# A change to a kernel

A Trainium2 kernel in raw Bass. Each change is traced through the code before it is run; then its result is given, and at the end why.

## The inputs

From the reference program:

~~~python
kernel_name = 'mk_pixart_seq_d2_seqx_r8_73e909'
~~~

The reference program's inputs, by name, type and shape:

~~~text
x: float32 [2, 512, 128]
ctx_1024: float32 [2, 77, 128]
cond_1024: float32 [2, 128]
L0_xcond_ln1_g: float32 [128]
L0_xcond_ln1_b: float32 [128]
L0_xcond_aff1_w: float32 [128, 256]
L0_xcond_aff1_b: float32 [256]
L0_xcond_ln2_g: float32 [128]
L0_xcond_ln2_b: float32 [128]
L0_xcond_aff2_w: float32 [128, 256]
L0_xcond_aff2_b: float32 [256]
L0_xcond_sa_qw: float32 [128, 128]
L0_xcond_sa_qb: float32 [128]
L0_xcond_sa_kw: float32 [128, 128]
L0_xcond_sa_kb: float32 [128]
L0_xcond_sa_vw: float32 [128, 128]
L0_xcond_sa_vb: float32 [128]
L0_xcond_sa_ow: float32 [128, 128]
L0_xcond_sa_ob: float32 [128]
L0_xcond_ca_qw: float32 [128, 128]
L0_xcond_ca_qb: float32 [128]
L0_xcond_ca_kw: float32 [128, 128]
L0_xcond_ca_kb: float32 [128]
L0_xcond_ca_vw: float32 [128, 128]
L0_xcond_ca_vb: float32 [128]
L0_xcond_ca_ow: float32 [128, 128]
L0_xcond_ca_ob: float32 [128]
L0_xcond_ffn_w1: float32 [128, 512]
L0_xcond_ffn_b1: float32 [512]
L0_xcond_ffn_w2: float32 [512, 128]
L0_xcond_ffn_b2: float32 [128]
L1_xcond_ln_gamma: float32 [128]
L1_xcond_ln_beta: float32 [128]
L1_xcond_Wq: float32 [128, 128]
L1_xcond_Wk: float32 [128, 128]
L1_xcond_Wv: float32 [128, 128]
L1_xcond_router_W: float32 [384, 3]
L1_xcond_router_b: float32 [3]
L1_xcond_e_w1: float32 [3, 384, 256]
L1_xcond_e_b1: float32 [3, 256]
L1_xcond_e_w2: float32 [3, 256, 128]
L1_xcond_e_b2: float32 [3, 128]
L1_xcond_gate_w1: float32 [384, 128]
L1_xcond_gate_b1: float32 [128]
L1_xcond_gate_w2: float32 [128, 128]
L1_xcond_gate_b2: float32 [128]
L1_xcond_out_w: float32 [128, 128]
L1_xcond_out_b: float32 [128]
~~~

## The kernel

This version passes the check below. Parts that the changes do not touch are left out, as marked.

~~~python
from contextlib import ExitStack
import concourse.bass as bass
from concourse import mybir
F32 = mybir.dt.float32
BF16 = mybir.dt.bfloat16
ALU = mybir.AluOpType
ACT = mybir.ActivationFunctionType
AX = mybir.AxisListType
B, L, D = 2, 512, 128
H, DH = 16, 8
LC = 77
DFF = 512
P = 128
QT = L // P
E, RH = 3, 256
RC = RH // P
NE = E * RC + 1
NF = DFF // P
EPS = 1e-5
SCALE = 1.0 / (DH ** 0.5)
SCALE1 = D ** -0.5
HEADS = 4
GROUPS = H // HEADS
PARTS = 3
Q_RUNS = [(0, 0, 3), (3, 1, 2), (5, 2, 1)]
K_RUNS = [(5, None, 1), (3, None, 2), (0, None, 3)]
STACK_DMAS = 16 * 3
STRIP_DMAS = 16 * 2
STACK = 6 * DH
STRIP = 64
VECTORS = [("ln1_g", 1), ("ln1_b", 1), ("aff1_b", 2), ("ln2_g", 1), ("ln2_b", 1), ("aff2_b", 2),
           ("sa_qb", 1), ("sa_kb", 1), ("sa_vb", 1), ("sa_ob", 1), ("ca_qb", 1), ("ca_kb", 1),
           ("ca_vb", 1), ("ca_ob", 1), ("ffn_b1", DFF // P), ("ffn_b2", 1), ("ln_gamma", 1),
           ("ln_beta", 1), ("e_b1", E * RC), ("gate_b1", 1), ("e_b2", E),
           ("cond", B)]
EARLY = [("vec", sum(n for _, n in VECTORS)), ("aff1_w", 2 * D), ("sa_qw", D), ("sa_kw", D),
         ("sa_vw", D)]
LATE = [("ctxT", B * LC), ("ca_kw", D), ("ca_vw", D), ("Wk", D), ("WqT", D), ("Wv", D),
        ("sa_ow", D), ("ca_qw", D), ("ca_ow", D), ("aff2_w", 2 * D), ("ffn_w1", DFF),
        ("ffn_w2", DFF), ("router_W", 3 * E), ("e_w1", 3 * E * RH), ("e_w2", E * RC * D),
        ("gate_w1", 3 * D), ("gate_w2", D), ("out_w", D)]
def places(fields):
    at, out = 0, {}
    for name, n in fields:
        out[name] = at
        at += n
    return out, at
VEC_AT, _ = places(VECTORS)
EARLY_AT, EARLY_N = places(EARLY)
LATE_AT, LATE_N = places(LATE)
SELF, CROSS = 0, 1
TWO_ONES = 1 + 0x3F80 / 2 ** 23
EVENTS = (4 * QT, 4)
OPENING = 2
LEAD = 8
BLOCKS = [(kind, k) for k in range(H // 4) for kind in ("q", "k")]
BUILT = H // 4
FIRST = 4
K_SLOTS = (0, 1, 2, 0, 1, 0)
Q_SLOTS = (0, 0, 0, 1, 1, 2)
ROUND = (0, 1, "M", "M", 2, "V", 3, "M", "M")
WITH_V = ROUND.index("V")
RING = GROUPS
HIDDEN_RING = (3, 6)
CHUNKS = (NE - 1,) + tuple(range(NE - 1))
def plan():
    steps = []
    units = [(kind, b, g) for kind in (SELF, CROSS) for b in range(B) for g in range(GROUPS)]
    rounds = [(u, kt) for u in units for kt in range(QT if u[0] == SELF else 1)]
    todo = [(u, e) for u in units for e in range(EVENTS[u[0]])]
    due = {}
    reach = 2 * GROUPS
    def maxima(last_unit):
        if todo and units.index(todo[0][0]) < last_unit:
            u, e = todo.pop(0)
            steps.append(("maxima", u, e))
            if e == EVENTS[u[0]] - 1:
                steps.append(("split",) + u)
    def put(n, place, step):
        due.setdefault((n, place), []).append(step)
    fill = [("turn_in",), ("block", 4), ("block", 5), ("block", 6), ("block", 7), ("early_v", 0)]
    later = [("early_q",), ("early_k",), ("early_v", 1)]
    steps.append(("stack0",))
    maxima(1)
    for n in range(EVENTS[SELF] - 1):
        maxima(1)
        if n % 2 and fill:
            steps.append(fill.pop(0))
    maxima(2)
    maxima(2)
    steps.append(later.pop(0))
    steps.append(("mrows",) + units[0])
    for n in range(LEAD - 2):
        maxima(2)
        if n % 2 == 0 and later:
            steps.append(later.pop(0))
    steps.append(("stack1",))
    put(0, len(ROUND) - 1, ("ctx_k",))
    put(1, len(ROUND) - 1, ("ctx_v",))
    put(1, len(ROUND) - 1, ("stack_x",))
    put(3, 0, ("strips_q1",))
    put(7, 0, ("strips_k1",))
    for n, step in ((3, "small_ln"), (4, "small_hidden"), (7, "small_router")):
        put(n, len(ROUND) - 1, (step,))
    put(11, 0, ("strips_x",))
    for n in range(3):
        put(11 + n, len(ROUND) - 1, ("fold", n))
    for n, (unit, kt) in enumerate(rounds):
        kind, b, g = unit
        at = units.index(unit)
        last = kt == (QT if kind == SELF else 1) - 1
        if unit == (CROSS, 1, 0):
            steps.append(("values",) + rounds[n - 1] + (n - 1,))
            chain = [step for where in sorted(due) for step in due[where] if step[0] != "reach"]
            due.clear()
            gather, natural, normalise, turn, project, residual = chain
            def group_maxima():
                for _ in range(EVENTS[CROSS]):
                    maxima(len(units))
            steps.extend([gather, ("xblock", 0), ("xblock", 1), natural, normalise, ("xblock", 2)])
            group_maxima()
            steps.extend([turn, ("xblock", 3)])
            group_maxima()
            steps.extend([project, residual, ("xblock", 4), ("mrows", CROSS, 1, 0), ("xblock", 5), ("norm", 0, 0)])
            group_maxima()
            steps.extend([("mrows", CROSS, 1, 1), ("xblock", 6), ("xblock", 7), ("norm_back", 0, 0)])
            group_maxima()
            for c in range(NF):
                steps.append(("ffn1", 0, c))
                if c < 2:
                    steps.append(("mrows", CROSS, 1, GROUPS - 2 + c))
            for c in range(NF):
                put(n + c // 2, WITH_V - 1 + 2 * (c % 2), ("ffn2", 0, c))
            put(n + 2, 0, ("norm", 1, 0))
            put(n + 3, len(ROUND) - 1, ("norm_back", 1, 0))
        if kind == SELF and kt == 2 and units[at + 1][0] == SELF:
            put(n, WITH_V + 2, ("mrows",) + units[at + 1])
        if unit == (SELF, 1, GROUPS - 1):
            put(n, WITH_V + 2, ("mrows", CROSS, 0, kt))
        if last and g % 2 == 1:
            r = g // 2
            put(n + 1, WITH_V + 1, ("gather", kind, b, r))
            put(n + 2, 0 if kind == SELF else WITH_V + 1, ("natural", kind, b, r))
            put(n + 2, 1 if kind == SELF else WITH_V + 2, ("normalise", kind, b, r))
            if r == 1:
                put(n + 2, WITH_V + 2, ("turn", kind, b))
                put(n + 3, WITH_V - 1, ("project", kind, b))
                put(n + 3, WITH_V, ("residual", kind, b))
                if kind == SELF:
                    put(n + 3, len(ROUND) - 1, ("queries", b))
                    put(n + 4, 1, ("rests", b))
                    put(n + 5, len(ROUND) - 1, ("reach", (3 + b) * GROUPS))
                    if b == 0:
                        put(n + 7, len(ROUND) - 1, ("strips_q",))
        for place, token in enumerate(ROUND):
            for step in due.pop((n, place), []):
                if step[0] == "reach":
                    reach = step[1]
                else:
                    steps.append(step)
            if token == "M":
                maxima(reach)
            elif token == "V" and n and unit != (CROSS, 1, 0):
                steps.append(("values",) + rounds[n - 1] + (n - 1,))
            elif token == "V":
                pass
            else:
                steps.append(("scores", unit, kt, n, token))
                steps.append(("exps", unit, kt, n, token))
# ... lines 170 to 188 left out
def hidden(b, first, end):
    return [(half, b, c) for c in range(first, end) for half in ("hidden_x", "hidden_ev")]
def counts(steps):
    seen, out = {}, []
    for s in steps:
        k = s[0]
        out.append(seen.get(k, 0))
        seen[k] = out[-1] + 1
    return out
def block_program(nc, x_nat, x_T, early, late, router_b, rows, out):
    steps = plan()
    nth = counts(steps)
    TURNS = {"mrows": "mT_out", "natural": "o_out", "turn": "oT_out", "project": "x_out",
             "queries": "rest_qx", "ctx_k": "kxf_out", "ctx_v": "v1_out", "small_ln": "ln_copied",
             "small_hidden": "hidden_copied", "small_router": "router_copied", "fold": "fold_out"}
    bank_reader, before = [], ("v_out", 2)
# ... lines 205 to 208 left out
        elif st[0] in TURNS:
# ... lines 210 to 220 left out
    ROUNDS = sum(s[0] == "scores" for s in steps) // HEADS
    CROSS_1 = ROUNDS - GROUPS
    split_nth = {s[1:]: nth[i] for i, s in enumerate(steps) if s[0] == "split"}
    mrows_nth = {s[1:]: nth[i] for i, s in enumerate(steps) if s[0] == "mrows"}
    queries_nth = {s[1]: nth[i] for i, s in enumerate(steps) if s[0] == "queries"}
    with ExitStack() as ctx:
        def sb(name, shape, dt=F32):
            return ctx.enter_context(nc.sbuf_tensor(name, shape, dt))
        def psum(name, shape, dt=F32):
            return ctx.enter_context(nc.psum_tensor(name, shape, dt))
        def sem(name):
            return ctx.enter_context(nc.semaphore(name))
# ... lines 233 to 251 left out
        QS = sb("QS", [P, B, H // 2, L], BF16)
        KS = sb("KS", [P, B, H // 2, L], BF16)
        QX = sb("QX", [P, B, H // 2, L], BF16)
        KX = sb("KX", [P, H // 2, B * LC], BF16)
# ... lines 256 to 265 left out
        VS = sb("VS", [P, B * QT, H, 32])
        VX = sb("VX", [LC, B, H, 32])
        PT = sb("PT", [P, 2, HEADS, L])
# ... lines 269 to 272 left out
        U = sb("U", [P, 2, L])
        rden = sb("rden", [P, 2, QT, 8])
        O = sb("O", [P, QT, D])
        OT = sb("OT", [P, L])
        csa = sb("csa", [P, 2])
        kT1 = sb("kT1", [P, B * LC])
        kfold = sb("kfold", [P, B * LC])
        v1 = sb("v1", [LC, B, D])
        hbias = sb("hbias", [P, E * RC + 1, B])
        rbias = sb("rbias", [P, B, E])
        hT = VS[:, :, :, :].rearrange("p (b a) h c -> p b (a h c)", b=B).rearrange("p b (f t) -> p b f t", t=L)
        s1 = sb("s1", [P, B, QT, LC])
        mx1 = sb("mx1", [P, B, QT])
        sum1 = sb("sum1", [P, B, QT])
        rec1 = sb("rec1", [P, B, QT])
        p1T = sb("p1T", [LC, B, L])
        evT = sb("evT", [P, B, L])
        lg = sb("lg", [P, B, QT, E])
        rmx = sb("rmx", [P, B, QT])
        rsum = sb("rsum", [P, B, QT])
        rrec = sb("rrec", [P, B, QT])
        ehf = [w[:, :, :, :].rearrange("p b k t -> p (b k t)").bitcast(F32) for w in (QS, KS)]
        acc = PT[:, 0, 0:2, :]
        gT = PT[:, 0, 2:4, :]
        y = PT[:, 1, 0:2, :]
        S = psum("S", [P, 3, 512])
        ST = psum("ST", [P, 3, 512])
        UP = psum("UP", [P, 512])
        MB = psum("MB", [P, 512])
        MB16 = MB[:, :].bitcast(BF16)
        def bank(b, i):
            n = 4 * b + i
            if n < 4:
                return ST[:, n, :] if n < 3 else S[:, 2, :]
            return [S[:, 0, :], S[:, 1, :], UP[:, :], MB[:, :]][n - 4]
        def block_bank(n):
            if n < FIRST:
                return [ST[:, 2, :], S[:, 2, :], ST[:, 0, :], MB[:, :]][n]
            return [ST[:, 1, :], ST[:, 2, :], ST[:, 0, :]][(n - FIRST) % 3]
        def mlp_bank(b, c):
            return S[:, c % 2, :] if b == 0 else bank(b, c)
        def mlp_out_bank(b):
            return S[:, 0, :] if b == 0 else bank(b, 3)
        def eh(b, c):
            return ehf[b][:, c * L:(c + 1) * L]
        def norm_bank(site, b, i):
            return S[:, i, :] if (site, b) == (1, 0) else bank(b, i)
        def hidden_bank(b, c):
            if b == 0:
                return bank(0, c % HIDDEN_RING[0])
            return [bank(1, 0), bank(1, 1), bank(0, 2), bank(0, 3), bank(0, 0), bank(0, 1)][c % HIDDEN_RING[1]]
        def expert_bank(b, e):
            return [bank(0, 3), bank(0, 1), bank(0, 2)][e] if b == 0 else [bank(1, 3), bank(1, 1), bank(0, 2)][e]
        def gate_bank(b):
            return bank(0, 3) if b == 0 else bank(1, 2)
        scr_q = nc.dram_tensor("scr_q", [B + 1, 6, P, L], BF16, kind="Internal").ap()
        scr_k = nc.dram_tensor("scr_k", [B, 6, P, L], BF16, kind="Internal").ap()
        scr_kx = nc.dram_tensor("scr_kx", [6, P, B * LC], BF16, kind="Internal").ap()
        def ve(name, i=0, n=1):
            at = EARLY_AT["vec"] + VEC_AT[name] + i
            return w_early[:, at:at + n]
        def we(name, i=0, n=D):
            at = EARLY_AT[name] + i * D
            return w_early[:, at:at + n]
        def wl(name, i=0, n=D):
            at = LATE_AT[name] + i * D
            return w_late[:, at:at + n]
        names = """ld_x0 ld_x1 ld_early ld_xT ld_late ld_small ident16_set ident_set consts ones_set vs_set late_set zeros_set
            selq_zero selk_zero selq_set selk_set kones_set
            aff_ready aff_out stats_out rstd_in rstd_out bn_out normed_out normT_ready xnT_out0 xnT_out1
            q_ready k_ready v_ready q1_out k1_out v_out q2_out k2_out rest_q rest_k q3_out k3_out
            block_ready block_act block_dve qf_ready qf_out split1
            stack_q0 stack_k0 strips_0 stack_q1 stack_k1 stack_qx0 stack_kx strips_1 strips_qx0 xblock_ready xblock_act
            ctx_ready ctx_v_ready kxf_out split_x strips_kx vx_out kT1_out v1_out
            ln_ready hidden_ready router_ready ln_copied hidden_copied router_copied
            mod_step mod2_step mod2_out small_out
            s_ready max_out mp1 mp2 mparts mrows_ready mT_out mrows_in0 mrows_in1
            st_ready exp_out u_ready u_out nat_ready rden_out o_out turn_ready oT_out
            proj_ready x_out qx_ready qx1_out qxf_out split_qx rest_qx qx2_out qx3_out
            n_ready n_stats n_aggr n_var n_rstd n_normed nT_ready nT_out0 nT_out1
            f_ready f_out f2_ready x3_out l_s_ready l_max l_sub l_exp l_sum l_rec l_p l_pT l_pT_out
            l_ev l_ev_out r_ready r_lg r_mx r_sub r_exp r_sum r_rec r_p
            fold_ready fold_out x3_nat a0_step a0_out
            e_ready e_out gate_ready gate_sum gate_out expert_ready acc_step acc_out t_out y_out
            stored""".split()
        s = {n: sem(n) for n in names}
        block = ctx.enter_context(nc.Block())
        def stack(eng, scr, dense, runs, done, parts):
            for at, first, times in runs:
                name, n = parts[times - 1 if first is None else first]
                eng.wait_ge(s[name], n)
                if first is None:
                    src = dense[:, 0:times, :]
                else:
                    src = dense[:, first:first + 1, :].to_broadcast([P, times, dense.shape[2]])
                eng.dma_start(scr[at:at + times].rearrange("i p t -> p i t"), src).then_inc(done, 16)
        def strips(eng, dst, scr, done, k0=0):
            for q in range(2):
                src = scr[:, 64 * q:64 * q + 64, :].rearrange("i (d k) t -> i d k t", d=DH)
                eng.dma_start(dst[STRIP * q:STRIP * q + STACK, k0:, :].rearrange("p k t -> p (k t)"),
                              src[:, :, k0:, :].rearrange("i d k t -> i d (k t)")).then_inc(done, 16)
        @block.sync
        def _(sp):
            sp.dma_start(xn[:, 0:QT, :], x_nat[:, 0:QT, :]).then_inc(s["ld_x0"], 16)
            sp.dma_start(w_early[:, :], early).then_inc(s["ld_early"], 16)
            sp.dma_start(xn[:, QT:B * QT, :], x_nat[:, QT:B * QT, :]).then_inc(s["ld_x1"], 16)
            sp.dma_start(w_late[:, :], late).then_inc(s["ld_late"], 16)
            sp.dma_start(xT[:, :, :], x_T).then_inc(s["ld_xT"], 16)
            sp.dma_start(rb_row[:, :], router_b).then_inc(s["ld_small"], 16)
            sp.dma_start(wide_rows[:, :, :], rows).then_inc(s["ld_small"], 16)
            for i, step in enumerate(steps):
                if step[0] == "mrows":
                    kind, b, g = step[1:]
                    n = nth[i]
                    sp.wait_ge(s["mT_out"], n + 1)
                    dst = QS if kind == SELF else QX
                    for q in range(2):
                        row = STRIP * q + STACK
                        sp.dma_start(dst[row:row + PARTS, b, 2 * g:2 * g + 2, :],
                                     mT[2 * PARTS * q:2 * PARTS * (q + 1), n % 2, :]
                                     ).then_inc(s[f"mrows_in{n % 2}"], 16)
                elif step[0] == "stack1":
                    stack(sp, scr_q[1], part1[:, 0, :, :], Q_RUNS, s["stack_q1"], [("split1", x) for x in (1, 3, 4)])
                    stack(sp, scr_k[1], part1[:, 1, :, :], K_RUNS, s["stack_k1"], [("split1", x) for x in (5, 7, 8)])
                elif step[0] == "strips_q1":
                    sp.wait_ge(s["stack_q1"], STACK_DMAS)
                    strips(sp, QS[:, 1, :, :], scr_q[1], s["strips_1"])
                elif step[0] == "strips_k1":
                    sp.wait_ge(s["late_set"], 1)
                    sp.wait_ge(s["stack_k1"], STACK_DMAS)
                    strips(sp, KS[:, 1, :, :], scr_k[1], s["strips_1"])
                elif step[0] == "stack_x":
                    stack(sp, scr_kx, partx[:, :, :], K_RUNS, s["stack_kx"], [("split_x", x) for x in (1, 3, 4)])
                elif step[0] == "strips_x":
                    sp.wait_ge(s["ones_set"], 2)
                    sp.wait_ge(s["stack_kx"], STACK_DMAS)
                    strips(sp, KX[:, :, :], scr_kx, s["strips_kx"])
            for b in range(B):
                for half in range(2):
                    sp.wait_ge(s["y_out"], 2 * b + half + 1)
                    sp.dma_start(out[b, half * L // 2:(half + 1) * L // 2, :].rearrange("(t p) d -> p t d", p=P),
                                 y[:, b, half * L // 2:(half + 1) * L // 2].rearrange("p (t d) -> p t d", d=D)
                                 ).then_inc(s["stored"], 16)
            sp.wait_ge(s["stored"], 2 * 16 * B)
        @block.gpsimd
        def _(pool):
            g = nc.gpsimd
            def select_ones(t, n, sem, pattern):
                pool.wait_ge(s["zeros_set"], n)
                g.affine_select(out=t, in_=t, compare_op=ALU.not_equal, fill=1.0, base=0, pattern=pattern,
                                channel_multiplier=1).then_inc(sem, 1)
            g.memset(ident16[:, :], 0.0).then_inc(s["zeros_set"], 1)
            select_ones(ident16[:, :], 1, s["ident16_set"], [[-1, P]])
            g.memset(selk[:, :, :, :].bitcast(F32), 0.0).then_inc(s["selk_zero"], 1)
            g.memset(ident[:, :], 0.0).then_inc(s["zeros_set"], 1)
            select_ones(ident[:, :], 2, s["ident_set"], [[-1, P]])
            g.memset(half[:, :], -0.5).then_inc(s["zeros_set"], 1)
            def ones_columns(t, sem):
                v = t.rearrange("p a (r s j) c -> p (a r) s j c", s=2, j=HEADS)
                for sl in range(2):
                    g.memset(v[:, :, sl, :, 16 * sl + DH], 1.0).then_inc(sem, 1)
            pool.wait_ge(s["zeros_set"], 3)
            for b in range(B):
                pool.wait_ge(s["rstd_in"], b + 1)
                g.tensor_tensor(rstd[:, b * QT:(b + 1) * QT], rstd[:, b * QT:(b + 1) * QT],
                                half[:, b * QT:(b + 1) * QT], ALU.pow).then_inc(s["rstd_out"], 1)
            g.memset(ones_row[:, :], 1.0).then_inc(s["consts"], 1)
            def parts_of(full, dense, sem, n):
                g.tensor_copy(dense[:, 0, :], full).then_inc(sem, 1)
                pool.wait_ge(sem, n + 1)
                g.tensor_tensor(full, full, dense[:, 0, :], ALU.subtract).then_inc(sem, 1)
                pool.wait_ge(sem, n + 2)
                g.tensor_copy(dense[:, 1, :], full).then_inc(sem, 1)
                pool.wait_ge(sem, n + 3)
                g.tensor_tensor(dense[:, 2, :], full, dense[:, 1, :], ALU.subtract).then_inc(sem, 1)
            for i, step in enumerate(steps):
                if step[0] == "split":
                    n = nth[i]
                    sl = n % RING
                    k, b, grp = step[1:]
                    pool.wait_ge(s["max_out"], event_at[(k, b, grp), EVENTS[k] - 1] + 1)
                    if n >= RING:
                        pool.wait_ge(s["mrows_ready"], n - RING + 1)
                    g.tensor_copy(mpart[:, sl, :, :, 0, :], negm[:, sl, :, :, :]).then_inc(s["mp1"], 1)
                    pool.wait_ge(s["mp1"], 2 * n + 1)
                    g.tensor_tensor(mrest[:, sl, :, :, :], negm[:, sl, :, :, :], mpart[:, sl, :, :, 0, :], ALU.subtract).then_inc(s["mp1"], 1)
                    pool.wait_ge(s["mp1"], 2 * n + 2)
                    g.tensor_copy(mpart[:, sl, :, :, 1, :], mrest[:, sl, :, :, :]).then_inc(s["mp2"], 1)
                    pool.wait_ge(s["mp2"], n + 1)
                    g.tensor_tensor(mpart[:, sl, :, :, 2, :], mrest[:, sl, :, :, :], mpart[:, sl, :, :, 1, :], ALU.subtract).then_inc(s["mparts"], 1)
                elif step[0] == "stack0":
                    stack(g, scr_q[0], part[:, 0, :, :], Q_RUNS, s["stack_q0"], [(x, 1) for x in ("q1_out", "q2_out", "q3_out")])
                    stack(g, scr_k[0], part[:, 1, :, :], K_RUNS, s["stack_k0"], [(x, 1) for x in ("k1_out", "k2_out", "k3_out")])
                    g.memset(KS[:, 0, BUILT:, :].bitcast(F32), TWO_ONES).then_inc(s["ones_set"], 1)
                    g.memset(KX[:, :, :].bitcast(F32), TWO_ONES).then_inc(s["ones_set"], 1)
                    g.memset(VS[:, 0:QT, :, :], 0.0).then_inc(s["vs_set"], 1)
                    pool.wait_ge(s["vs_set"], 1)
                    ones_columns(VS[:, 0:QT, :, :], s["vs_set"])
                    pool.wait_ge(s["ones_set"], 1)
                    pool.wait_ge(s["stack_q0"], STACK_DMAS)
                    strips(g, QS[:, 0, :, :], scr_q[0], s["strips_0"], BUILT)
                    pool.wait_ge(s["stack_k0"], STACK_DMAS)
                    strips(g, KS[:, 0, :, :], scr_k[0], s["strips_0"], BUILT)
                    g.memset(VS[:, QT:, :, :], 0.0).then_inc(s["vs_set"], 1)
                    g.memset(KS[:, 1, :, :].bitcast(F32), TWO_ONES).then_inc(s["late_set"], 1)
                    g.memset(VX[:, :, :, :], 0.0).then_inc(s["late_set"], 1)
                    pool.wait_ge(s["vs_set"], 4)
                    ones_columns(VS[:, QT:, :, :], s["vs_set"])
                    pool.wait_ge(s["late_set"], 2)
                    ones_columns(VX[:, :, :, :], s["late_set"])
                elif step[0] in ("early_q", "early_k"):
                    j = int(step[0] == "early_k")
                    pool.wait_ge(s["qf_out"], j + 1)
                    parts_of(qkf[:, j, :], part1[:, j, :, :], s["split1"], 4 * j)
                elif step == ("queries", 0):
                    pool.wait_ge(s["qxf_out"], 1)
                    parts_of(rest[:, 0, :], part[:, 0, :, :], s["split_qx"], 0)
                    stack(g, scr_q[B], part[:, 0, :, :], Q_RUNS, s["stack_qx0"], [("split_qx", x) for x in (1, 3, 4)])
                elif step[0] == "strips_q":
                    m = mrows_nth[SELF, 1, 2]
                    pool.wait_ge(s[f"mrows_in{m % 2}"], 32 * (m // 2 + 1))
                    pool.wait_ge(s["stack_qx0"], STACK_DMAS)
                    strips(g, QX[:, 0, :, :], scr_q[B], s["strips_qx0"])
                elif step[0] == "ctx_k":
                    pool.wait_ge(s["kxf_out"], 1)
                    parts_of(restx[:, :], partx[:, :, :], s["split_x"], 0)
                elif step[0] == "small_router":
                    pool.wait_ge(s["router_copied"], 1)
                    for j in range(2):
                        last = g.tensor_scalar(aff[:, 1, j, :], smalls[:, B * j:B * j + B], ve("aff2_b", j), None, ALU.add)
                    last.then_inc(s["mod2_step"], 1)
                    pool.wait_ge(s["mod2_step"], 1)
                    g.tensor_scalar(lnA[:, 1, :], aff[:, 1, 0, :], ve("ln2_g"), None, ALU.mult)
                    g.tensor_scalar(lnB[:, 1, :], aff[:, 1, 0, :], ve("ln2_b"), None, ALU.mult).then_inc(s["mod2_step"], 1)
                    pool.wait_ge(s["mod2_step"], 2)
                    g.tensor_tensor(lnB[:, 1, :], lnB[:, 1, :], aff[:, 1, 1, :], ALU.add).then_inc(s["mod2_out"], 1)
                    at = 2 * B
                    g.tensor_tensor(csa[:, 0:1], smalls[:, at:at + 1], ve("sa_ob"), ALU.add)
                    g.tensor_tensor(csa[:, 1:2], smalls[:, at + 1:at + 2], ve("ca_ob"), ALU.add)
                    at += 2
                    for b in range(B):
                        hp = smalls[:, at:at + B * NE].rearrange("p (c b) -> p c b", b=B)
                        g.tensor_tensor(hbias[:, 0:NE - 1, b], hp[:, 0:NE - 1, b], ve("e_b1", 0, NE - 1), ALU.add)
                        g.tensor_tensor(hbias[:, NE - 1:NE, b], hp[:, NE - 1:NE, b], ve("gate_b1"), ALU.add)
                    at += B * NE
                    g.tensor_copy(rbias[:, :, :], smalls[:, at:at + B * E].rearrange("p (b e) -> p b e", b=B)).then_inc(s["small_out"], 1)
                elif step[0] == "norm":
                    b = step[2]
                    pool.wait_ge(s["n_var"], nth[i] + 1)
                    g.tensor_tensor(rstd[:, b * QT:(b + 1) * QT], rstd[:, b * QT:(b + 1) * QT],
                                    half[:, b * QT:(b + 1) * QT], ALU.pow).then_inc(s["n_rstd"], 1)
        @block.tensor
        def _(pe):
            mm = nc.tensor.matmul
            pe.wait_ge(s["ld_early"], 16)
            cond = ve("cond", 0, B)
            for i in range(2):
                last = mm(MB[:, B * i:B * i + B], we("aff1_w", i), cond, start=True, stop=True)
            last.then_inc(s["aff_ready"], 1)
            pe.wait_ge(s["ident16_set"], 1)
            pe.wait_ge(s["ident_set"], 1)
            wide = ident16[:, :].unsqueeze(1).to_broadcast([P, QT, P])
            def warm():
                for _ in range(OPENING):
                    mm(UP[:, :], ident16[:, :], wide, start=True, stop=True)
            warm()
            def turn_in(b, dst):
                for t in range(QT):
                    pe.wait_ge(s["normed_out"], b * QT + t + 1)
                    last = nc.tensor.transpose(dst[:, t * P:(t + 1) * P], normed[:, b * QT + t, :], ident[:, :])
                last.then_inc(s["normT_ready"], 1)
            def project_v(b, dst):
                for t in range(QT):
                    last = mm(dst[:, t * P:(t + 1) * P], xnT[:, b, t * P:(t + 1) * P], we("sa_vw"), start=True, stop=True)
                last.then_inc(s["v_ready"], 1)
            turn_in(0, ST[:, 0, :])
            warm()
            pe.wait_ge(s["xnT_out0"], 1)
            mm(S[:, 0, :], we("sa_qw"), xnT[:, 0, :], start=True, stop=True).then_inc(s["q_ready"], 1)
            mm(S[:, 1, :], we("sa_kw"), xnT[:, 0, :], start=True, stop=True).then_inc(s["k_ready"], 1)
            def block_part(n, p):
                kind, k = BLOCKS[n]
                sel, j = (selq, 0) if kind == "q" else (selk, 1)
                return mm(block_bank(n), sel[:, p, k, :], part[:, j, p, :], start=(p == 0), stop=(p == PARTS - 1))
            pe.wait_ge(s["selq_set"], 6)
            pe.wait_ge(s["selk_set"], 6)
            pe.wait_ge(s["mod_step"], 1)
            for p, (qs, ks) in enumerate((("q1_out", "k1_out"), ("q2_out", "k2_out"), ("q3_out", "k3_out"))):
                for j, done in enumerate((qs, ks)):
                    pe.wait_ge(s[done], 1)
                    for n in range(j, FIRST, 2):
                        last = block_part(n, p)
                        if p == PARTS - 1:
                            last.then_inc(s["block_ready"], 1)
            def maxima(unit, e):
                kind, b, g = unit
                n = event_at[unit, e]
                if n < 3:
                    pe.wait_ge(*((s["rest_q"], 1), (s["rest_k"], 1), (s["block_dve"], 1))[n])
                if kind == SELF and b == 0 and g >= GROUPS // 2:
                    pe.wait_ge(s["strips_0"], 2 * STRIP_DMAS)
                elif kind == SELF and b == 0:
                    pe.wait_ge(s["block_dve"], 1)
                    pe.wait_ge(s["block_act"], 4 * g + 2 * (e // 2 % 2) + 1)
                elif kind == SELF:
                    pe.wait_ge(s["strips_1"], 2 * STRIP_DMAS)
                elif b == 0:
                    pe.wait_ge(s["strips_qx0"], STRIP_DMAS)
                    pe.wait_ge(s["strips_kx"], STRIP_DMAS)
                else:
                    pe.wait_ge(s["xblock_act"], g + 1)
                    pe.wait_ge(s["max_out"], event_at["xblock", 2 * g + 1] + 1)
                if n >= 3:
                    pe.wait_ge(s["max_out"], n - 2)
                p = e % 2
                r = slice(STRIP * p, STRIP * p + STACK)
                if kind == SELF:
                    i, jj = e // 4, e // 2 % 2
                    last = mm(S[:, n % 3, :], QS[r, b, 2 * g + jj, i * P:(i + 1) * P],
                              KS[r, b, 2 * g + jj, :], start=True, stop=True)
                else:
                    for t in range(2):
                        for jj in range(2):
                            q0 = (2 * (e // 2) + t) * P
                            last = mm(S[:, n % 3, (2 * t + jj) * LC:(2 * t + jj + 1) * LC],
                                      QX[r, b, 2 * g + jj, q0:q0 + P], KX[r, 2 * g + jj, b * LC:(b + 1) * LC],
                                      start=True, stop=True)
                last.then_inc(s["s_ready"], 1)
            def scores(unit, kt, n, j):
                kind, b, g = unit
                if n == 0:
                    pe.wait_ge(s["block_act"], len(BLOCKS) - 1)
                if n == CROSS_1:
                    pe.wait_ge(s["xblock_act"], GROUPS)
                m = mrows_nth[unit]
                pe.wait_ge(s[f"mrows_in{m % 2}"], 32 * (m // 2 + 1))
                k = HEADS * n + j
                if k >= 3:
                    pe.wait_ge(s["exp_out"], k - 2)
                r = slice(STRIP * (j % 2), STRIP * (j % 2) + STACK + PARTS)
                block = 2 * g + j // 2
                if kind == SELF:
                    mm(ST[:, k % 3, :], KS[r, b, block, kt * P:(kt + 1) * P], QS[r, b, block, :],
                       start=True, stop=True).then_inc(s["st_ready"], 1)
                else:
                    mm(ST[0:LC, k % 3, :], KX[r, block, b * LC:(b + 1) * LC], QX[r, b, block, :],
                       start=True, stop=True).then_inc(s["st_ready"], 1)
            def values(unit, kt, n):
                kind, b, g = unit
                nk = QT if kind == SELF else 1
                first = g % 2 == 0 and kt == 0
                final = g % 2 == 1 and kt == nk - 1
                w = (kind * B + b) * 2 + g // 2
                if first:
                    if w:
                        pe.wait_ge(s["u_out"], w)
                    else:
                        pe.wait_ge(s["v_out"], 2 * B)
                    if kind == CROSS:
                        pe.wait_ge(s["vx_out"], 2)
                        if b == 1:
                            pe.wait_ge(s["xblock_act"], GROUPS)
                pe.wait_ge(s["exp_out"], HEADS * (n + 1))
                for j in range(HEADS):
                    h = HEADS * g + j
                    if kind == SELF:
                        last = mm(UP[32 * j:32 * j + 32, :], VS[:, b * QT + kt, h, :], PT[:, n % 2, j, :],
                                  start=first, stop=final)
                    else:
                        last = mm(UP[32 * j:32 * j + 32, :], VX[:, b, h, :], PT[0:LC, n % 2, j, :],
                                  start=first, stop=final)
                last.then_inc(s["u_ready"], 1)
            for i, step in enumerate(steps):
                kind = step[0]
                if kind in TURNS:
# ... lines 648 to 663 left out
                elif kind == "xblock":
                    k = step[1]
                    if k % 2:
                        n = event_at[step]
                        pe.wait_ge(s["max_out"], n - 2)
                        dst, done = S[:, n % 3, :], "s_ready"
                    else:
                        dst, done = (ST[:, 2, :], UP[:, :])[k // 2 % 2], "xblock_ready"
                        if k == 0:
                            pe.wait_ge(s["exp_out"], HEADS * CROSS_1)
                        elif k == 2:
                            pe.wait_ge(s["u_out"], 3 * B)
                        else:
                            pe.wait_ge(s["xblock_act"], k // 2 - 1)
                    for p, out in enumerate(("qx1_out", "qx2_out", "qx3_out")):
                        if k == 0:
                            pe.wait_ge(s[out], 1)
                        last = mm(dst, selq[:, p, k, :], part[:, 0, p, :], start=(p == 0), stop=(p == PARTS - 1))
                    last.then_inc(s[done], 1)
                elif kind == "turn_in":
                    turn_in(1, UP[:, :])
# ... lines 685 to 855 left out
        def _(act):
            a = nc.scalar.activation
            def first_part(ps, bias, dense, out_sem):
                a(dense, ps, ACT.Identity, bias=bias).then_inc(out_sem, 1)
# ... lines 860 to 867 left out
            def values_out(b, ps):
                act.wait_ge(s["v_ready"], b + 1)
                act.wait_ge(s["vs_set"], 3 * b + 3)
                dst = VS[:, b * QT:(b + 1) * QT, :, :].rearrange("p a (r s j) c -> p (a r) s j c", s=2, j=HEADS)
                src = ps.rearrange("p (ar s j d) -> p ar s j d", s=2, j=HEADS, d=DH)
                for sl in range(2):
                    nc.scalar.copy(dst[:, :, sl, :, 16 * sl:16 * sl + DH], src[:, :, sl, :, :]).then_inc(s["v_out"], 1)
            act.wait_ge(s["q_ready"], 1)
            first_part(S[:, 0, :], ve("sa_qb"), part[:, 0, 0, :], s["q1_out"])
# ... lines 877 to 882 left out
            def block_out(n, ready):
                kind, k = BLOCKS[n]
                act.wait_ge(s["block_ready"], ready)
                if kind == "q":
                    a(QS[:, 0, k, :], block_bank(n), ACT.Identity).then_inc(s["block_act"], 1)
                else:
                    a(KS[:, 0, k, :], block_bank(n), ACT.Identity, bias=kones[:, :]).then_inc(s["block_act"], 1)
            block_out(0, 1)
            block_out(2, 2)
            act.wait_ge(s["kones_set"], 1)
            block_out(3, 4)
            for i, step in enumerate(steps):
# ... lines 895 to 905 left out
                elif kind == "xblock" and step[1] % 2 == 0:
                    k = step[1]
                    act.wait_ge(s["xblock_ready"], k // 2 + 1)
                    nc.scalar.copy(QX[:, 1, k, :], ST[:, 2, :] if k // 2 % 2 == 0 else UP[:, :]).then_inc(s["xblock_act"], 1)
                elif kind == "turn_in":
                    act.wait_ge(s["normT_ready"], 2)
# ... lines 912 to 923 left out
                elif kind == "ctx_v":
                    act.wait_ge(s["ctx_v_ready"], 1)
                    act.wait_ge(s["late_set"], 4)
                    dst = VX[:, :, :, :].rearrange("p a (r s j) c -> p (a r) s j c", s=2, j=HEADS)
                    src = MB[0:LC, 0:B * D].rearrange("p (ar s j d) -> p ar s j d", s=2, j=HEADS, d=DH)
                    for sl in range(2):
                        nc.scalar.copy(dst[:, :, sl, :, 16 * sl:16 * sl + DH], src[:, :, sl, :, :]).then_inc(s["vx_out"], 1)
                    nc.scalar.copy(v1[:, :, :], MB[0:LC, B * D:2 * B * D].rearrange("p (b d) -> p b d", b=B)).then_inc(s["v1_out"], 1)
                elif kind == "small_ln":
# ... lines 933 to 959 left out
                elif kind == "queries":
# ... lines 961 to 964 left out
                    else:
                        act.wait_ge(s["stack_qx0"], STACK_DMAS)
                        first_part(MB[:, :], ve("ca_qb"), part[:, 0, 0, :], s["qx1_out"])
                elif kind == "norm_back":
# ... lines 969 to 1014 left out
        def _(dve):
# ... lines 1016 to 1019 left out
            for slot, p in enumerate(Q_SLOTS):
                v.tensor_copy(slot_of(selq, p, slot), dense_columns(ident16)).then_inc(s["selq_set"], 1)
            v.tensor_reduce(kones[:, :], ident16[:, :].rearrange("p (q c) -> p q c", q=2)[:, :, STACK:STACK + PARTS],
                            AX.XY, ALU.add).then_inc(s["kones_set"], 1)
            def moments_in(b):
                dve.wait_ge(s[f"ld_x{b}"], 16)
                for t in range(b * QT, (b + 1) * QT):
                    v.bn_stats(stats[:, t, :], xn[:, t, :]).then_inc(s["bn_out"], 1)
                for t in range(b * QT, (b + 1) * QT):
                    dve.wait_ge(s["bn_out"], t + 1)
                    last = v.bn_aggr(mv[:, t, :], stats[:, t, :])
                last.then_inc(s["stats_out"], 1)
                dve.wait_ge(s["stats_out"], b + 1)
                v.tensor_scalar(rstd[:, b * QT:(b + 1) * QT], mv[:, b * QT:(b + 1) * QT, 1], EPS, None, ALU.add).then_inc(s["rstd_in"], 1)
            def normalise_in(b):
                dve.wait_ge(s["rstd_out"], b + 1)
                for t in range(b * QT, (b + 1) * QT):
                    v.tensor_scalar(normed[:, t, :], xn[:, t, :], mv[:, t, 0:1], rstd[:, t:t + 1],
                                    ALU.subtract, ALU.mult).then_inc(s["normed_out"], 1)
# ... lines 1039 to 1043 left out
            def later_parts(ps, bias, dense, rem, n, outs):
                first, r, second, third = [s[x] for x in outs]
                dve.wait_ge(first, n)
                v.scalar_tensor_tensor(rem, ps, bias, dense[:, 0, :], ALU.add, ALU.subtract).then_inc(r, 1)
                dve.wait_ge(r, n)
                v.tensor_copy(dense[:, 1, :], rem).then_inc(second, 1)
                dve.wait_ge(second, n)
                v.tensor_tensor(dense[:, 2, :], rem, dense[:, 1, :], ALU.subtract).then_inc(third, 1)
# ... lines 1052 to 1060 left out
            dve.wait_ge(s["kones_set"], 1)
            v.tensor_scalar(KS[:, 0, 0, :], block_bank(1), kones[:, :], None, ALU.add).then_inc(s["block_dve"], 1)
            for i, step in enumerate(steps):
                kind = step[0]
# ... lines 1065 to 1077 left out
                elif kind == "xblock" and step[1] % 2:
                    n = event_at[step]
                    dve.wait_ge(s["s_ready"], n + 1)
                    v.tensor_copy(QX[:, 1, step[1], :], S[:, n % 3, :]).then_inc(s["max_out"], 1)
                elif kind == "normalise":
                    n = nth[i]
# ... lines 1084 to 1120 left out
                elif kind == "norm_back":
# ... lines 1122 to 1125 left out
                    for t in range(QT):
                        k = b * QT + t
                        src = xn[:, k, :] if site else norm_bank(site, b, 0)[:, t * P:(t + 1) * P]
                        last = v.tensor_scalar(normed[:, k, :], src, mv[:, k, 0:1],
                                               rstd[:, k:k + 1], ALU.subtract, ALU.mult)
                    last.then_inc(s["n_normed"], 1)
# ... lines 1132 to 1208 left out
def e_w1(wl, c, part):
    if c == E * RC:
        return wl("gate_w1", part)
    return wl("e_w1", (part * E + c // RC) * RC + c % RC)
def router_w(w_late, part):
    at = LATE_AT["router_W"] + part * E
    return w_late[:, at:at + E]
def slot_of(sel, p, slot):
    return sel[:, p, :, :].rearrange("p k (q c) -> p k q c", q=2)[:, :, :, slot * DH:(slot + 1) * DH]
def dense_columns(ident16):
    return ident16[:, :].rearrange("p (q d k) -> p k q d", q=2, d=DH)
def last_round(steps, gather):
    _, kind, b, r = gather
    return max(s[3] for s in steps if s[0] == "values" and s[1] == (kind, b, 2 * r + 1))
def modulation(dve, v, s, aff, lnA, lnB, ps, ve, site, bias, g, bb, out_sem):
    for i in range(2):
        last = v.tensor_scalar(aff[:, site, i, :], ps[:, B * i:B * i + B], ve(bias, i), None, ALU.add)
    last.then_inc(s["mod_step"], 1)
    dve.wait_ge(s["mod_step"], 2 * site + 1)
    v.tensor_scalar(lnA[:, site, :], aff[:, site, 0, :], ve(g), None, ALU.mult)
    v.tensor_scalar(lnB[:, site, :], aff[:, site, 0, :], ve(bb), None, ALU.mult).then_inc(s["mod_step"], 1)
    dve.wait_ge(s["mod_step"], 2 * site + 2)
    v.tensor_tensor(lnB[:, site, :], lnB[:, site, :], aff[:, site, 1, :], ALU.add).then_inc(out_sem, 1)
def kernel(**inputs):
# ... lines 1233 to 1237 left out
    for k in ("sa_q", "sa_k", "ca_q", "ca_k"):
        a[k + "w"], a[k + "b"] = a[k + "w"][:, dense], a[k + "b"][dense]
    order = np.array([8 * q + 2 * g + jj for g in range(GROUPS) for jj in range(2) for q in range(2)])
    order = (order[:, None] * DH + np.arange(DH)).reshape(-1)
    for k in ("sa", "ca"):
        a[k + "_vw"], a[k + "_vb"], a[k + "_ow"] = a[k + "_vw"][:, order], a[k + "_vb"][order], a[k + "_ow"][order]
    def wide(w):
        n = w.shape[0] // P
        return w.reshape(n, P, -1).transpose(1, 0, 2).reshape(P, -1)
# ... lines 1247 to 1261 left out
    args = [nc.dram_tensor(k, v.shape, mybir.dt.from_np(v.dtype), kind="ExternalInput").ap() for k, v in feeds.items()]
    out = nc.dram_tensor("out_T", (B, L, D), F32, kind="ExternalOutput").ap()
# ... lines 1264 to 1267 left out
~~~

## The check

Each version is built for the chip and then run in the instruction-level simulator with its race detector on. The run must end, and the outputs must be finite and agree with the reference within bounds. A version can fail by a data race, a semaphore race, a deadlock, NaN or inf, wrong values, a read of memory that it has not written, or a refusal by the build. The simulator fills memory that was never written with NaN and refuses most reads of bytes that still belong to an earlier tile.

## Change 1, to the kernel above

~~~diff
--- before.py
+++ after.py
@@ -98,8 +98,8 @@
     put(0, len(ROUND) - 1, ("ctx_k",))
     put(1, len(ROUND) - 1, ("ctx_v",))
     put(1, len(ROUND) - 1, ("stack_x",))
-    put(3, 0, ("strips_q1",))
-    put(7, 0, ("strips_k1",))
+    put(3, 0, ("strips1", 0))
+    put(7, 0, ("strips1", 1))
     for n, step in ((3, "small_ln"), (4, "small_hidden"), (7, "small_router")):
         put(n, len(ROUND) - 1, (step,))
     put(11, 0, ("strips_x",))
@@ -366,11 +366,11 @@
                 else:
                     src = dense[:, first:first + 1, :].to_broadcast([P, times, dense.shape[2]])
                 eng.dma_start(scr[at:at + times].rearrange("i p t -> p i t"), src).then_inc(done, 16)
-        def strips(eng, dst, scr, done, k0=0):
+        def strips(eng, dst, scr, done, k0=0, k1=H // 2):
             for q in range(2):
                 src = scr[:, 64 * q:64 * q + 64, :].rearrange("i (d k) t -> i d k t", d=DH)
-                eng.dma_start(dst[STRIP * q:STRIP * q + STACK, k0:, :].rearrange("p k t -> p (k t)"),
-                              src[:, :, k0:, :].rearrange("i d k t -> i d (k t)")).then_inc(done, 16)
+                eng.dma_start(dst[STRIP * q:STRIP * q + STACK, k0:k1, :].rearrange("p k t -> p (k t)"),
+                              src[:, :, k0:k1, :].rearrange("i d k t -> i d (k t)")).then_inc(done, 16)
         @block.sync
         def _(sp):
             sp.dma_start(xn[:, 0:QT, :], x_nat[:, 0:QT, :]).then_inc(s["ld_x0"], 16)
@@ -394,13 +394,13 @@
                 elif step[0] == "stack1":
                     stack(sp, scr_q[1], part1[:, 0, :, :], Q_RUNS, s["stack_q1"], [("split1", x) for x in (1, 3, 4)])
                     stack(sp, scr_k[1], part1[:, 1, :, :], K_RUNS, s["stack_k1"], [("split1", x) for x in (5, 7, 8)])
-                elif step[0] == "strips_q1":
+                elif step[0] == "strips1":
+                    k = step[1] * GROUPS
                     sp.wait_ge(s["stack_q1"], STACK_DMAS)
-                    strips(sp, QS[:, 1, :, :], scr_q[1], s["strips_1"])
-                elif step[0] == "strips_k1":
+                    strips(sp, QS[:, 1, :, :], scr_q[1], s["strips_1"], k, k + GROUPS)
                     sp.wait_ge(s["late_set"], 1)
                     sp.wait_ge(s["stack_k1"], STACK_DMAS)
-                    strips(sp, KS[:, 1, :, :], scr_k[1], s["strips_1"])
+                    strips(sp, KS[:, 1, :, :], scr_k[1], s["strips_1"], k, k + GROUPS)
                 elif step[0] == "stack_x":
                     stack(sp, scr_kx, partx[:, :, :], K_RUNS, s["stack_kx"], [("split_x", x) for x in (1, 3, 4)])
                 elif step[0] == "strips_x":
@@ -492,7 +492,8 @@
                     m = mrows_nth[SELF, 1, 2]
                     pool.wait_ge(s[f"mrows_in{m % 2}"], 32 * (m // 2 + 1))
                     pool.wait_ge(s["stack_qx0"], STACK_DMAS)
-                    strips(g, QX[:, 0, :, :], scr_q[B], s["strips_qx0"])
+                    for k in (0, GROUPS):
+                        strips(g, QX[:, 0, :, :], scr_q[B], s["strips_qx0"], k, k + GROUPS)
                 elif step[0] == "ctx_k":
                     pool.wait_ge(s["kxf_out"], 1)
                     parts_of(restx[:, :], partx[:, :, :], s["split_x"], 0)
@@ -575,9 +576,9 @@
                     pe.wait_ge(s["block_dve"], 1)
                     pe.wait_ge(s["block_act"], 4 * g + 2 * (e // 2 % 2) + 1)
                 elif kind == SELF:
-                    pe.wait_ge(s["strips_1"], 2 * STRIP_DMAS)
+                    pe.wait_ge(s["strips_1"], 2 * STRIP_DMAS * (g // 2 + 1))
                 elif b == 0:
-                    pe.wait_ge(s["strips_qx0"], STRIP_DMAS)
+                    pe.wait_ge(s["strips_qx0"], STRIP_DMAS * (g // 2 + 1))
                     pe.wait_ge(s["strips_kx"], STRIP_DMAS)
                 else:
                     pe.wait_ge(s["xblock_act"], g + 1)
~~~

### Trace

**Step 1. The hunks.**
- `plan`: `("strips_q1",)` at round 3 and `("strips_k1",)` at round 7 become `("strips1", 0)` and `("strips1", 1)`.
- `strips`: gains `k1=H // 2`. Both the destination and the `scr` slice become `k0:k1`.
- SP: one branch `strips1` with `k = step[1] * GROUPS`. It writes `QS[:, 1]` and `KS[:, 1]`, blocks `k..k+3`, reads `scr_q[1]` and `scr_k[1]`, and increments `strips_1`.
- Pool, `strips_q`: two calls over `QX[:, 0]`, blocks 0..3 and 4..7, incrementing `strips_qx0`.
- PE, `maxima`: the `strips_1` threshold becomes `2 * STRIP_DMAS * (g // 2 + 1)`, and the `strips_qx0` threshold becomes `STRIP_DMAS * (g // 2 + 1)`.

**Step 2. Do the new slices cover the same bytes?** `H // 2` = 8 and `GROUPS` = 4, so the calls cover k 0..3 and 4..7. The destination `dst[64q:64q+48, k0:k1, :]` is 48 partitions by 4*512 contiguous bf16 elements. The source splits 64 rows as `(d k)` with d = 8 and k = 8. Keeping four consecutive k gives shape 6, 8, 2048, with contiguous rows, and 6*8 = 48 matches. The calls with `BUILT` and `strips_x` use the default `k1` = 8, which equals the old open slice. Addressing closes here.

**Step 3. Do the group thresholds match the blocks?** Group g reads blocks `2 * g + jj`: g = 0 and 1 use 0..3, g = 2 and 3 use 4..7. `STRIP_DMAS` = 32. One `strips1` step issues two Q and two K DMAs, so 64 increments, and both steps give 128. The waits are 64 for g = 0, 1 and 128 for g = 2, 3. For `strips_qx0` each call gives 32, with waits of 32 and then 64. The totals are reachable. They balance if the first half's increments always come first, which remains to be tested.

**Step 4. Can SP now deadlock at round 3?** `("strips1", 0)` waits for `stack_q1`, then `late_set` ≥ 1, then `stack_k1`. The stack DMAs were issued by SP at `stack1`, the last of them after `split1` reached 8. Pool produces `split1` in `early_q` and `early_k`, steps placed before `stack1` and after `stack0`. The `late_set` memset of `KS[:, 1]` sits inside Pool's `stack0` branch, ahead of those. Everything SP waits for has therefore already been issued or passed by Pool. The later `mrows` for unit (SELF,0,2) is only delayed. No cycle appears.

**Step 5. Does the early K strip race with the ones fill?** The memset `KS[:, 1, :, :]` increments `late_set`, and `sp.wait_ge(s["late_set"], 1)` precedes both K halves. The first `late_set` increment in Pool's code is that memset's. The VX memset follows it, and this wait is the same as before the change. The `mrows` DMA writes rows 48..50 and 112..114 of `QS`, while the strips write 0..47 and 64..111, so those are disjoint.

**Step 6. When does PE first wait for `strips_1`, relative to the second half?** In `plan`, `maxima(1)` runs once plus 15 times, giving 16 events. `maxima(2)` then runs 2 + 6 times, giving 24. Each round has four "M" tokens. Unit (SELF,1,0) starts at event 4*16 = 64, and 24 + 4n = 64 gives n = 10. The first wait of 64 therefore comes in round 10. The steps `("strips1", 0)` and `("strips1", 1)` are in the list at rounds 3 and 7. PE does not touch `strips_1` before either of them.

**Step 7. Does anything on SP make the first four DMAs finish before the next four are issued?** The SP sequence is as follows:
- round 1: `stack_x` (after `stack1`)
- round 2: `mrows` (SELF,0,1)
- round 3: four DMAs on `strips_1`
- round 6: `mrows` (SELF,0,2), which waits for `mT_out`
- round 7: waits for `stack_q1`, `late_set` and `stack_k1`, all already satisfied, then four more DMAs on `strips_1`

The `mT_out` wait concerns the transposed maxima of batch 0, which read `QS` and `KS` batch 0 and are gated by `block_act` or `strips_0`. None of the waits names `strips_1`, and no consumer of batch 1 strips precedes round 7. The first four DMAs can still be in flight when the second four start.

**Step 8. What does a wait of 64 then prove?** Eight DMAs share one semaphore, with 128 increments possible. Each DMA's 16 need not land together. The Trainium skill's page "DMA: Bandwidth & Descriptors" says completion is not FIFO per issuing engine, and that two in-flight DMAs sharing one semaphore can fill each other's count. For example, 15 increments from the second K DMA of half 0 plus one from a Q DMA of half 1 complete the 64. PE would pass while a share of `KS[:, 1, 0:4]` had not landed. Before the change, the wait of 64 was the full total of the four DMAs on that semaphore, so every one had to be complete. Now different increments can meet the same wait.

**Step 9. Is `strips_qx0` the same?** Pool runs `for k in (0, GROUPS): strips(...)` with no wait between, so four DMAs start back to back at about round 22. `reach` becomes 12 at the end of round 20. The SELF events end at 128, and 24 + 4n = 128 gives n = 26, so the first CROSS maxima with `strips_qx0` ≥ 32 come in round 26. With 64 increments possible from four DMAs in flight, a count of 32 identifies neither pair. The neighbouring `strips_kx` ≥ 32 is a full total and cannot rescue the Q blocks. This is a second instance of the fault, and even plainer.

**Step 10. Does a different wait cover the reads?** For (SELF,1,0), `maxima` waits for `strips_1` and, through `n >= 3`, for `max_out` ≥ n - 2, which concerns the S bank only. `scores` waits for `mrows_in`, which follows from the maxima themselves. None proves that blocks 0..3 landed. For g = 2, 3 the wait of 128 is a full total and is sound. The loads `ld_x0` and `ld_x1` on the same SP queue have separate semaphores, and `mrows_in` alternates over two, so the printed code elsewhere does not lean on queue order for partial counts.

**Step 11. Weighing.** Addressing, totals and the absence of deadlock hold. Values would probably be right on an ordinary schedule, since the early DMAs have rounds to land. The ambiguity is in the program's structure on every schedule: `strips_1` ≥ 64 in round 10, then `strips_qx0` ≥ 32 in round 26. The unlanded read of `KS` or `QS` is the possible data race behind it, but the ambiguous wait is met before that read. The forecast is that the race detector reports a semaphore race, first on `strips_1`. What doubt remains is whether the detector treats DMAs of one queue as ordered.

Verdict before the run: it fails with a semaphore race (chance of passing: 12 in 100).

### Result

The version failed with a semaphore race.

~~~text
SemaphoreRace: PE (I-948) waits for semaphore $153 strips_1 >= 64, which can be met by SP (I-84) (incremented it to 16), SP (I-85) (incremented it to 32), SP (I-88) (incremented it to 48), SP (I-89) (incremented it to 64) and also by SP (I-94) (incremented it to 80), SP (I-95) (incremented it to 96), SP (I-98) (incremented it to 112), SP (I-99) (incremented it to 128): on hardware the wait may pass after either.
~~~

## Trying a fix

Step 8 found this fault: PE (I-948) waits for `strips_1` >= 64, which SP's first four DMAs (I-84 to I-89) or its second four (I-94 to I-99) can fill. Step 9 names the twin on `strips_qx0` >= 32. The patch orders each second half after the first half's completions.

~~~diff
--- before.py
+++ after.py
@@ -397,4 +397,6 @@
                 elif step[0] == "strips1":
                     k = step[1] * GROUPS
+                    if k:
+                        sp.wait_ge(s["strips_1"], 2 * STRIP_DMAS)
                     sp.wait_ge(s["stack_q1"], STACK_DMAS)
                     strips(sp, QS[:, 1, :, :], scr_q[1], s["strips_1"], k, k + GROUPS)
@@ -494,4 +496,6 @@
                     pool.wait_ge(s["stack_qx0"], STACK_DMAS)
                     for k in (0, GROUPS):
+                        if k:
+                            pool.wait_ge(s["strips_qx0"], STRIP_DMAS)
                         strips(g, QX[:, 0, :, :], scr_q[B], s["strips_qx0"], k, k + GROUPS)
                 elif step[0] == "ctx_k":
~~~

SP and Pool now wait for 64 and 32, the full counts issued so far, before the second halves. Later increments are thus ordered after those that PE counts, and the waits for 128 and 64 remain totals. No semaphore is added. Neither new wait can close a cycle, because its DMAs are already issued and depend on no engine. The remaining risk is a fault in left-out lines that the semaphore race hid. Chance of passing: 93 in 100.

The patched version passed the check.

The run confirms that no fault is left for the check to find in the patched version, which was not run on a chip. The two waits cure the fault: each second half is issued only after the first half's full count. They give up the overlap of the two halves' transfers and hold SP and Pool there. The `strips_qx0` wait was not tested alone, so the need for it is not proven by a run.

## Why change 1 failed

The deciding rule comes from the Trainium skill's page "DMA: Bandwidth & Descriptors": completion is not FIFO per issuing engine, and DMAs in flight on one semaphore can fill each other's count. A partial count is sound once the later increments are ordered after the counted ones.

Before the change each of these waits named its semaphore's full total. A chip is exposed too: PE could read `QS` or `KS` blocks that have not landed. No chip run shows this (not run).

The trace in hindsight. Steps 7 and 8 decided it, and both hold: no wait separates the two groups of four DMAs, and 48 + 15 + 1 increments already make 64. Recounted, 24 + 4n gives round 10 for event 64 and round 26 for event 128, as the trace has it. The result settles the doubt left in step 11 for this wait: the detector does not treat the increments of these DMAs, though issued on one queue, as ordered. Step 9's second fault was not reported; the patched version mends it as well, with Pool's wait for 32 before the second half.

When a group of DMAs on one semaphore is split into stages and a consumer waits for a partial count, check that the later stage is issued only after the consumer's wait or after the earlier count is known to be reached; otherwise give each stage its own semaphore, waited for at its full total, or let the consumer wait for the full total of all stages.
